# A change to a kernel

A Trainium2 kernel in raw Bass. Each change is traced through the code before it is run; then its result is given, and at the end why.

## The inputs

The reference program's inputs, by name, type and shape:

~~~text
x: float32 [16, 256, 512]
ctx_2048: float32 [16, 256, 512]
mask_BxS2_ik0: int32 [16, 256]
mask_BxS2_bf1: bool [16, 256]
L0_xattn_q_w: float32 [512, 512]
L0_xattn_q_b: float32 [512]
L0_xattn_kv_w: float32 [512, 1024]
L0_xattn_kv_b: float32 [1024]
L0_xattn_out_w: float32 [512, 512]
L0_xattn_out_b: float32 [512]
L0_xattn_postnorm_w: float32 [512]
L0_xattn_mlp_w1: float32 [512, 2048]
L0_xattn_mlp_b1: float32 [2048]
L0_xattn_mlp_w2: float32 [2048, 512]
L0_xattn_mlp_b2: float32 [512]
L1_xattn_Wq: float32 [512, 512]
L1_xattn_Wk: float32 [512, 512]
L1_xattn_Wv: float32 [512, 512]
L1_xattn_Wo: float32 [512, 512]
L1_xattn_ln_gamma: float32 [512]
L1_xattn_ln_beta: float32 [512]
L1_xattn_gate: float32 [1]
~~~

## The kernel

This version passes the check below. Parts that the changes do not touch are left out, as marked.

~~~python
import concourse.bass as bass
from concourse import mybir
import itertools
from contextlib import ExitStack
F32 = mybir.dt.float32
F32R = mybir.dt.float32r
ALU = mybir.AluOpType
ACT = mybir.ActivationFunctionType
AXIS_X = mybir.AxisListType.X
P = 128
B = 16
S = 256
D = 512
FB = D // P
HEADS = 16
DH = D // HEADS
HG = P // DH
QT = S // P
HIDDEN = 4 * D
MB = HIDDEN // P
SPLIT = 3
MASK_ROW = SPLIT * DH
SHIFT_ROW = MASK_ROW + 1
ROWS_MAX = SHIFT_ROW
ROWS_ALL = SHIFT_ROW + 2
MASKED = -1.0e30
RMS_EPS = 1e-6
LN_EPS = 1e-5
CHUNK = 512
# ... lines 30 to 32 left out
def f32(ap):
    return ap.bitcast(F32)
# ... lines 35 to 47 left out
def unit_stage(room, u):
    return room[:, 2 * (u % 2), :].rearrange("p (f n) -> p f n", f=FB)
class MlpParts:
    def __init__(self, room, arena, feats, hidden_ps, norm_w_col, given):
        self.room, self.arena, self.feats, self.hidden_ps = room, arena, feats, hidden_ps
        self.norm_w_col, self.given = norm_w_col, given
        self.norm = room[:, 1, :].rearrange("p (f s) -> p f s", f=FB)
    def w1_part(self, u, part, which):
        quarter = UNITS[u][1]
        return self.arena[which][:, part, CHUNK * quarter:CHUNK * (quarter + 1)]
    def w1_high(self, act, u, part):
        act.wait_ge(self.given[f"raw_loaded{u % 2}"], 16 * (u // 2 + 1))
        act.activation(self.w1_part(u, part, 0), unit_stage(self.room, u)[:, part, :], ACT.Identity,
                       scale=self.norm_w_col[:, part:part + 1]).then_inc(self.given["w_high"], 1)
    def w1_low(self, dve, u, part):
        dve.wait_ge(self.given["w_high"], FB * u + part + 1)
# ... lines 64 to 69 stand in the diff
        act.activation(self.feats[0][:, f, :], self.norm[:, f, :], ACT.Copy).then_inc(self.given["norm_high"], 1)
    def norm_low(self, dve, c, f):
        dve.wait_ge(self.given["norm_high"], FB * c + f + 1)
        dve.tensor_tensor(self.feats[1][:, f, :], self.norm[:, f, :], f32(self.feats[0][:, f, :]), ALU.subtract
                          ).then_inc(self.given["norm_low"], 1)
    def up(self, pe, c, m):
        for f in range(FB):
            if isinstance(c, int) and c == 0 and m % FB == 0:
                pe.wait_ge(self.given["w_low"], FB * UNITS.index((1, m // FB)) + f + 1)
            if m == 0:
                pe.wait_ge(self.given["norm_low"], FB * c + f + 1)
            n = product(pe, self.hidden_ps[:, m % 4, :], [w[:, f, P * m:P * (m + 1)] for w in self.arena],
                        [t[:, f, :] for t in self.feats], f == 0, f == FB - 1)
# ... lines 83 to 89 stand in the diff
    def make_constants(self, pool):
        pool.memset(self.vec["half_power"][:, :], -0.5)
        pool.memset(self.vec["eps"][:, :], LN_EPS).then_inc(self.given["ln_const_made"], 1)
    def norm_stats(self, dve):
        stat, ln_stats = self.vec["stat"], self.vec["ln_stats"]
# ... lines 95 to 103 left out
    def norm_scale(self, dve):
        stat = self.vec["stat"]
# ... lines 106 to 143 left out
def attention_layer(nc, layer, query_src, key_src, mask_src, weights, vectors, residual_src,
                    mask_rows, result, room, given, norm_room, ident, arena, feats, banks, vec=None,
                    source_stored=None, load_ahead=None, ahead=None):
    first = layer == 0
    KEYS = 2 * S if first else S
# ... lines 149 to 153 left out
    PROBS = 5
    PSTEPS = FB * KB
    NT, NK, NQ = FB, FB, (FB // 2 if first else 0)
    ITEMS = NT + NK + NQ
    HALF = HEADS // 2
    HALVES = 2
    GROUPS = FB // HALVES
    WIDTH = S + KEYS
# ... lines 162 to 164 left out
    STACK_DMAS = HG * 4 + 1
# ... lines 166 to 169 left out
    MIXED = NT + NK - 1
    SLOT = [("share", 0)] + [("v", t) for t in range(PLAIN_V)] + [("item", k) for k in range(MIXED)]
# ... lines 172 to 178 stand in the diff
    TURN_SLOT = AFTER_T
    NORM_SLOT = AFTER_T
# ... lines 181 to 191 left out
    ctx = ExitStack()
    with ctx:
        def sb(name, shape, dt=F32):
            return ctx.enter_context(nc.sbuf_tensor(f"l{layer}_{name}", shape, dt))
        def sem(name):
            return given[name] if name in given else ctx.enter_context(nc.semaphore(f"l{layer}_{name}"))
# ... lines 198 to 204 left out
        BUFFERS = [1, 1] if first else [2, 1]
        stacks = [[sb(f"stack{half}_{n}", [ROWS_ALL, HALF, WIDTH], F32R) for n in range(BUFFERS[half])]
# ... lines 207 to 220 left out
        o_norm = sb("o_norm", [P, 2, S])
        oT = [sb(f"oT_{p}", [P, FB, S], F32R) for p in "hl"]
        rows = sb("rows", [P, QT, D])
        if first:
            half_power = sb("half_power", [P, 1])
            eps = sb("eps", [P, QT])
            per_row = sb("per_row", [P, QT])
            stat = sb("stat", [P, QT, 8])
            nT = inv_sum
            squares = nT[:, :, :].rearrange("p (t a) s -> p t (a s)", t=QT)
            bq, bk, bv = (sb(n, [P, FB]) for n in ("bq", "bk", "bv"))
            bo = sb("bo", [P, D])
            mask_raw = probs[PROBS - 1][0:B, 0:S].bitcast(mybir.dt.int32)
            mask_tile = probs[PROBS - 1][0:B, S:S + KEYS]
# ... lines 235 to 246 stand in the diff
        raw_loaded = [sem(f"raw_loaded{n}") for n in range(2)]
        w_turned, w_high, w_low = sem("w_turned"), sem("w_high"), sem("w_low")
        vec_loaded, mask_loaded, mask_made, mask_stored, any_loaded, ones_late_made = (
            sem(n) for n in ("vec_loaded", "mask_loaded", "mask_made", "mask_stored", "any_loaded", "ones_late_made"))
        setup_step = sem("setup_step")
        tokens_loaded, item_done, high_done, low_done, part_done = (
            sem(n) for n in ("tokens_loaded", "item_done", "high_done", "low_done", "part_done"))
        v_shared, v_done, v_copied, v_late_copied = sem("v_shared"), sem("v_done"), sem("v_copied"), sem("v_late_copied")
        ln_step, stats_done, ln_rstd_done, ln_scaled, ln_done = (
            sem(n) for n in ("ln_step", "stats_done", "ln_rstd_done", "ln_scaled", "ln_done"))
        stack_loaded = [sem(f"stack_loaded{h}") for h in range(HALVES)]
        scores_done, max_done, sum_done, shift_made, shift_turned, shift_copied = (
# ... lines 259 to 264 left out
        out_done, rows_loaded, rows_biased, rows_done = (
            sem(n) for n in ("out_done", "rows_loaded", "rows_biased", "rows_done"))
        mean_sq_done, mean_done, rstd_step, rstd_done, norm_done, norm_turned, nT_done, stored = (
# ... lines 268 to 271 left out
        if first:
# ... lines 273 to 281 left out
            for u, w, scale in ((3, wq, SCALE), (2, wo, 1.0)):
                src = stage[u % 2].rearrange("p (f n) -> p f n", f=FB)
                for c in range(2):
                    part = slice(2 * c, 2 * c + 2)
# ... lines 286 to 308 left out
        def steps_of(slot, a):
            at_first = isinstance(a, int) and a == 0
            counts, begun = (STEPS_AT_FIRST, 0) if at_first else (STEPS_IN_SLOT, AHEAD)
# ... lines 312 to 316 left out
        def sums_later(slot):
            kind, n = SLOT[slot]
            return (kind == "item" and n < NT) or (kind == "share" and not first)
        def kind_of(slot, p, a):
            if not 0 <= slot < SLOTS:
                return None, None
            kind, n = SLOT[slot]
            return (kind, n) if (p if kind == "item" else a) is not None else (None, n)
        def vectors_to_load():
            def column(vec):
                return vec.rearrange("(f p) -> p f", p=P)
            if first:
                kvb = vectors["kv_b"].rearrange("(f p two) -> p f two", p=P, two=2)
# ... lines 330 to 337 stand in the diff
            sp.dma_start(tokens[:, 0:QT, :], x_view[b]).then_inc(tokens_loaded, 16)
            sp.dma_start(tokens[:, QT:2 * QT, :], c_view[b]).then_inc(tokens_loaded, 16)
        def stack_of(parity):
            return [buffers[parity % len(buffers)] for buffers in stacks]
# ... lines 342 to 360 left out
        block = ctx.enter_context(nc.Block())
        @block.sync
        def _(sp):
            def load_raw(u):
                sp.dma_start(raw_view(u), raw[u]).then_inc(raw_loaded[u % 2], 16)
            if first:
# ... lines 367 to 374 stand in the diff
            if first:
                sp.dma_start(mask_raw, mask_src).then_inc(mask_loaded, 16)
# ... lines 377 to 389 stand in the diff
                    at_least(sp, norm_turned if first else stored, a if first else 16 * a)
                    sp.dma_start(rows[:, :, :], res_view[a]).then_inc(rows_loaded, 16)
                if p is not None and not (isinstance(p, int) and (p == B - 1 or (not first and p == 0))):
                    sp.wait_ge(item_done, ITEMS * p + NT)
                    load_tokens(sp, p + 1)
                def load_shift(half):
                    sp.wait_ge(shift_copied, HALVES * a + half + 1)
                    for part in range(2):
                        sp.dma_start(
                            f32(stack[half][SHIFT_ROW + part:SHIFT_ROW + part + 1, :, Q_COLS]),
                            f32(shiftT[HALF * part:HALF * (part + 1), half:half + 1, :]),
# ... lines 401 to 406 stand in the diff
                        sp.wait_ge(low_done, lows_of(p, half))
# ... lines 408 to 413 stand in the diff
                if first and prev is not None:
                    sp.wait_ge(nT_done, prev + 1)
                    sp.dma_start(result[prev], nT[:, :, :]).then_inc(stored, 16)
                if not first and a is not None and p is not None:
                    load_stack(0, range(0, 1))
# ... lines 419 to 428 stand in the diff
                            sp.wait_ge(shifted_done, PSTEPS * a + PSTEPS // HALVES * (half + 1))
                        load_stack(half, range(HG) if first or a is None or half else range(1, HG))
                if a is not None and not first:
                    sp.wait_ge(rows_done, QT * (a + 1))
                    sp.dma_start(out_view[a], rows[:, :, :]).then_inc(stored, 16)
# ... lines 434 to 441 left out
                    iteration(2 * i + 1, 2 * i, 2 * i - 1, 1)
                iteration(B - 2, B - 3, B - 4, 0)
# ... lines 444 to 450 stand in the diff
                sp.wait_ge(stored, 16 * B)
        @block.gpsimd
        def _(pool):
            if first:
                make_identity(pool, ident, ident_made)
# ... lines 456 to 470 left out
            def ln_rstd(b):
                pool.wait_ge(stats_done, b + 1)
                for t in range(QT):
                    pool.tensor_tensor(stat[:, t, 1:2], stat[:, t, 1:2], eps[:, 0:1], ALU.add).then_inc(rstd_step, 1)
                pool.wait_ge(rstd_step, QT * (b + 1))
# ... lines 476 to 481 stand in the diff
                n.then_inc(ln_scaled, 1)
                pool.wait_ge(ln_scaled, b + 1)
                for t in range(QT):
# ... lines 485 to 490 stand in the diff
                    for t in range(QT):
                        n = pool.tensor_tensor(rows[:, t, :], rows[:, t, :], bo[:, :], ALU.add)
                    n.then_inc(rows_biased, 1)
                    pool.wait_ge(mean_sq_done, a + 1)
                    pool.tensor_tensor(stat[:, :, 0], stat[:, :, 0], per_row[:, :], ALU.mult).then_inc(mean_done, 1)
# ... lines 496 to 498 left out
                    for t in range(QT):
                        n = pool.tensor_tensor(stat[:, t, 2:3], stat[:, t, 1:2], half_power[:, 0:1], ALU.pow)
                    n.then_inc(rstd_done, 1)
                    if isinstance(a, int) and a == B - 1:
                        return
                    pool.wait_ge(rstd_done, a + 1)
                    pool.tensor_tensor(stat[:, :, 4], stat[:, :, 2], eps[:, :], ALU.add)
# ... lines 506 to 521 stand in the diff
                pool.wait_ge(ones_late_made, 1)
            pool.wait_ge(ones_made, 2)
# ... lines 524 to 529 left out
        def _(act):
            def split_high(n):
                u, src, (high, _low), scale = split_ops[n]
                if first:
                    act.wait_ge(raw_loaded[u % 2], 16 * (u // 2 + 1))
                else:
# ... lines 536 to 547 stand in the diff
                if k < NT:
                    if not isinstance(b, int) or b > 0:
                        if k < FB - 1:
                            act.wait_ge(v_shared, (FB - 1) * (b - 1) + k + 1)
                        else:
                            act.wait_ge(v_done, KB * b)
# ... lines 554 to 631 left out
            def second_pass_of_four_keys(p, a):
# ... lines 633 to 655 left out
                exps(a, 12)
                exps(a, 13)
# ... lines 658 to 671 stand in the diff
            def iteration(p, a, prev):
                if first and prev is not None:
                    square_rows(prev)
                for slot in range(SLOTS + 1):
                    kind, n = kind_of(slot - 1, p, a)
# ... lines 677 to 681 left out
                    kind, n = kind_of(slot, p, a)
# ... lines 683 to 701 left out
            for kind, n in FIRST:
                if kind == "split":
                    split_high(n)
                else:
# ... lines 706 to 713 left out
                    if not first and n in (NT + 1, NT + 2):
                        act.wait_ge(low_done, NT + GROUPS)
                        move_stack(act, stack_of(0), 0, FIRST_OF_ACT[0][n - NT - 1], range(SPLIT))
            iteration(1, 0, None)
            with act.Fori(2, B) as i:
                iteration(i, i - 1, i - 2)
# ... lines 720 to 739 stand in the diff
                dve.scalar_tensor_tensor(low, src, scale, f32(high), ALU.mult, ALU.subtract).then_inc(w_low, 1)
            def vectors_ready():
                if first:
                    dve.wait_ge(vec_loaded, 16 * VECTORS)
                    dve.tensor_scalar(bq[:, :], bq[:, :], SCALE, None, ALU.mult).then_inc(setup_step, 1)
                    dve.wait_ge(setup_step, 1)
# ... lines 746 to 761 left out
            def layer_norm_stats(b):
                dve.wait_ge(tokens_loaded, 32 * (b + 1))
                for t in range(QT):
                    n = dve.bn_stats(ln_stats[:, t, :], tokens[:, QT + t, :])
                n.then_inc(ln_step, 1)
                dve.wait_ge(ln_step, 2 * b + 1)
                dve.memset(stat[:, :, 3:4], 0.0)
                for t in range(QT):
                    n = dve.bn_aggr(stat[:, t, 0:2], ln_stats[:, t, :])
                n.then_inc(stats_done, 1)
# ... lines 772 to 830 left out
            def finish(a):
                dve.wait_ge(out_done, a + 1)
                if not first:
                    dve.wait_ge(rows_loaded, 16 * (a + 1))
                    for t in range(QT):
                        dve.scalar_tensor_tensor(rows[:, t, :], item_ps[t][:, :], gate_b[:, bass.ds(a, 1)],
                                                 rows[:, t, :], ALU.mult, ALU.add).then_inc(rows_done, 1)
                    return
                dve.wait_ge(rows_biased, a + 1)
                for t in range(QT):
                    dve.tensor_tensor(rows[:, t, :], item_ps[t][:, :], rows[:, t, :], ALU.add).then_inc(rows_done, 1)
# ... lines 842 to 855 left out
            def iteration(p, a, prev):
                for slot in range(SLOTS + 1):
                    steps = steps_of(slot, a) if a is not None and slot < SLOTS else []
                    kind, n = kind_of(slot, p, a)
# ... lines 860 to 871 left out
                    kind, n = kind_of(slot - 1, p, a)
# ... lines 873 to 882 left out
                norm_next = not first and p is not None and not (isinstance(p, int) and p == B - 1)
                if first:
# ... lines 885 to 896 stand in the diff
                        low(p, MIXED)
                    o_low(a, 0)
                    normalise(a, 1)
                    if norm_next:
                        layer_norm_stats(p + 1)
                    o_low(a, 1)
                    if norm_next:
# ... lines 904 to 927 stand in the diff
                else:
                    if n == NT:
                        if first:
                            make_mask()
# ... lines 932 to 934 left out
            with dve.Fori(2, B - 1) as i:
                iteration(i, i - 1, i - 2)
# ... lines 937 to 946 stand in the diff
            pe.wait_ge(ident_made, 2)
            def turn_weights(n):
                u, ps, _parts, _scale = split_ops[n]
                pe.wait_ge(raw_loaded[u % 2], 16 * (u // 2 + 1))
                if n >= RING:
                    pe.wait_ge(w_low, n - RING + 1)
# ... lines 953 to 960 left out
            def item(b, a, k, step=None):
# ... lines 962 to 977 left out
                else:
                    g = k - NT
                    if not first:
                        parts = [(wq, g), (wk, g)]
                    elif g < NK:
                        parts = [(wk, g)]
                    else:
                        parts = [(wq, 2 * (g - NK)), (wq, 2 * (g - NK) + 1)]
# ... lines 986 to 1235 left out
            if first:
# ... lines 1237 to 1239 left out
                ahead.parts.up(pe, 0, 2)
def unit_source(w1, w2, u):
    which, quarter = UNITS[u]
    if which == 1:
# ... lines 1244 to 1251 stand in the diff
    def load_first(self, sp):
        self.load_unit(sp, 0)
        for e in range(CHUNK // S):
            sp.dma_start(self.parts.norm[:, :, S * e:S * (e + 1)], self.nT[e]
                         ).then_inc(self.parts.given["norm_loaded"], 16)
        self.load_unit(sp, 1)
# ... lines 1258 to 1269 stand in the diff
            sp.dma_start(room[:, 2 * n, :].rearrange("p (f n) -> p f n", f=FB), w.rearrange("(f p) n -> p f n", p=P)
                         ).then_inc(given[f"raw_loaded{n}"], 16)
    def load_late_weights(sp):
        for n, w in ((0, wv), (1, wo)):
            sp.wait_ge(given["w_turned"], FB * (n + 1))
            sp.dma_start(room[:, 2 * n, :].rearrange("p (f n) -> p f n", f=FB), w.rearrange("(f p) n -> p f n", p=P)
                         ).then_inc(given[f"raw_loaded{n}"], 16)
    def load_tokens(sp, b):
        tokens = room[:, 1, :].rearrange("p (t d) -> p t d", t=2 * QT)
        if b:
            sp.wait_ge(given["item_done"], FB)
        for n, src in enumerate((x, context)):
# ... lines 1282 to 1288 stand in the diff
    LAG = 2
    LAG_AT_FIRST = 5
    HBUF = 3
    LAST = CHUNKS - 1
    parts = begun.parts
    room = parts.room
# ... lines 1295 to 1298 left out
    ctx = ExitStack()
    with ctx:
        def sb(name, shape, dt=F32):
            return ctx.enter_context(nc.sbuf_tensor(f"mlp_{name}", shape, dt))
        def sem(name):
            return given[name] if name in given else ctx.enter_context(nc.semaphore(f"mlp_{name}"))
        w2_sb = [sb(f"w2_{p}", [P, MB, D], F32R) for p in "hl"]
# ... lines 1306 to 1313 stand in the diff
        w_high, w_low, vec_loaded = (sem(n) for n in ("w_high", "w_low", "vec_loaded"))
        norm_loaded, norm_high, norm_low = sem("norm_loaded"), sem("norm_high"), sem("norm_low")
        up_done, gelu_done, hidden_low, down_done = (
            sem(n) for n in ("up_done", "gelu_done", "hidden_low", "down_done"))
        rows_loaded, rows_biased, rows_done, stored = (
            sem(n) for n in ("rows_loaded", "rows_biased", "rows_done", "stored"))
# ... lines 1320 to 1325 left out
        def _(sp):
            def load_norm(c):
                at_least(sp, norm_low, FB * c)
                for e in range(PAIR):
                    sp.dma_start(norm[:, :, S * e:S * (e + 1)], nT_view[c, e]).then_inc(norm_loaded, 16)
            def load_rows(c):
                at_least(sp, stored, 16 * TT * c)
                sp.dma_start(rows[:, :, :], x_view[c]).then_inc(rows_loaded, 16)
            def store(c):
# ... lines 1335 to 1349 stand in the diff
                store(c - 1)
                load_rows(c)
            sp.wait_ge(w_low, FB * len(UNITS))
# ... lines 1353 to 1358 stand in the diff
        @block.gpsimd
        def _(pool):
            ahead.make_constants(pool)
            pool.wait_ge(vec_loaded, 32)
            with pool.Fori(0, CHUNKS) as c:
# ... lines 1364 to 1366 left out
            stat, gamma, beta = (ahead.vec[n] for n in ("stat", "gamma", "beta"))
# ... lines 1368 to 1374 left out
                n = pool.tensor_tensor(stat[:, t, 2:3], stat[:, t, 1:2], ahead.vec["half_power"][:, 0:1], ALU.pow)
# ... lines 1376 to 1386 left out
        def _(act):
# ... lines 1388 to 1418 left out
            gelu(LAST, MB - 1)
            for n in range(3):
                ahead.weight_high(act, n)
# ... lines 1422 to 1427 stand in the diff
                for part in range(FB):
                    if UNITS[u][0] == 1:
                        parts.w1_low(dve, u, part)
                    else:
                        dve.wait_ge(w_high, FB * u + part + 1)
# ... lines 1433 to 1441 left out
            def finish(c):
                dve.wait_ge(down_done, MB * c + MB)
                dve.wait_ge(rows_biased, TT * c + TT)
                for t in range(TT):
                    dve.tensor_tensor(rows[:, t, :], sum_ps[t][:, :], rows[:, t, :], ALU.add).then_inc(rows_done, 1)
# ... lines 1447 to 1451 left out
            finish(0)
            with dve.Fori(1, LAST) as c:
                for m in range(MB):
                    low(c, m)
                norm_low_parts(c + 1)
# ... lines 1457 to 1462 stand in the diff
                    ahead.norm_scale(dve)
            for k in range(3):
                ahead.token_low(dve, k)
            low(LAST, MB - 1)
            for n in range(3):
                ahead.weight_low(dve, n)
# ... lines 1469 to 1475 stand in the diff
                if m >= 4:
                    pe.wait_ge(gelu_done, MB * c + m - 3)
                parts.up(pe, c, m)
            def down(c, m):
                if isinstance(c, int) and c == 0:
                    pe.wait_ge(w_low, FB * UNITS.index((2, m // QUARTER)) + m % QUARTER + 1)
                pe.wait_ge(hidden_low, MB * c + m + 1)
                for t in range(TT):
                    if m == 0:
# ... lines 1485 to 1491 stand in the diff
                        up(c, m)
                    if m >= LAG:
                        down(c, m - LAG)
            for m in range(UPS_AHEAD, MB + LAG_AT_FIRST):
                if m < MB:
# ... lines 1497 to 1515 left out
            for n in range(3, 6):
                pe.wait_ge(ahead.given["w_low"], n - 2)
                ahead.weight_turn(pe, n)
            pe.wait_ge(ahead.given["low_done"], FB)
            ahead.weight_turn(pe, 6)
# ... lines 1521 to 1526 stand in the diff
    mask_rows0 = nc.dram_tensor("mask_rows0", [B, 2 * S], F32).ap()
    mask_rows1 = nc.dram_tensor("mask_rows1", [B, S], F32).ap()
    with ExitStack() as ctx:
        def sem(name):
            return ctx.enter_context(nc.semaphore(name))
        room = ctx.enter_context(nc.sbuf_tensor("room", [P, 3, FB * CHUNK], F32))
        norm_room = ctx.enter_context(nc.sbuf_tensor("norm_room", [P, FB, S], F32))
        ident = ctx.enter_context(nc.sbuf_tensor("ident", [P, P], F32))
        norm_w = ctx.enter_context(nc.sbuf_tensor("norm_w", [P, FB], F32))
        arena = [ctx.enter_context(nc.sbuf_tensor(f"weights_{p}", [P, FB, HIDDEN], F32R)) for p in "hl"]
        feats = [ctx.enter_context(nc.sbuf_tensor(f"feats_{p}", [P, FB, CHUNK], F32R)) for p in "hl"]
        banks = ([ctx.enter_context(nc.psum_tensor(f"item_ps{n}", [P, D], F32)) for n in range(2)],
                 ctx.enter_context(nc.psum_tensor("score_ps", [P, 4, 512], F32)),
                 [ctx.enter_context(nc.psum_tensor(f"o_ps{n}", [P, D], F32)) for n in range(2)])
# ... lines 1541 to 1552 stand in the diff
            {"q_b": t["L0_xattn_q_b"], "kv_b": t["L0_xattn_kv_b"], "out_b": t["L0_xattn_out_b"],
             "post_w": t["L0_xattn_postnorm_w"], "norm_w": norm_w},
            t["x"], mask_rows0, nT, room, {"stored": norm_stored, "ident_made": ident_made}, norm_room, ident,
            arena, feats, banks, load_ahead=begun.load_first, ahead=begun)
# ... lines 1557 to 1575 stand in the diff
          "L0_xattn_kv_b", "L0_xattn_out_w", "L0_xattn_out_b", "L0_xattn_postnorm_w", "L0_xattn_mlp_w1",
          "L0_xattn_mlp_b1", "L0_xattn_mlp_w2", "L0_xattn_mlp_b2", "L1_xattn_Wq", "L1_xattn_Wk", "L1_xattn_Wv",
          "L1_xattn_Wo", "L1_xattn_ln_gamma", "L1_xattn_ln_beta", "L1_xattn_gate"]
# ... lines 1579 to 1594 left out
~~~

## The check

Each version is built for the chip and then run in the instruction-level simulator with its race detector on. The run must end, and the outputs must be finite and agree with the reference within bounds. A version can fail by a data race, a semaphore race, a deadlock, NaN or inf, wrong values, a read of memory that it has not written, or a refusal by the build. The simulator fills memory that was never written with NaN and refuses most reads of bytes that still belong to an earlier tile.

## Change 1, to the kernel above

~~~diff
--- before.py
+++ after.py
@@ -64,6 +64,13 @@
         dve.scalar_tensor_tensor(self.w1_part(u, part, 1), unit_stage(self.room, u)[:, part, :],
                                  self.norm_w_col[:, part:part + 1], f32(self.w1_part(u, part, 0)),
                                  ALU.mult, ALU.subtract).then_inc(self.given["w_low"], 1)
+    def first_w1_high(self, pool, u, part):
+        pool.wait_ge(self.given[f"raw_loaded{u % 2}"], 16)
+        pool.tensor_scalar(self.w1_part(u, part, 0), unit_stage(self.room, u)[:, part, :],
+                           self.norm_w_col[:, part:part + 1], None, ALU.mult).then_inc(self.given["w_high"], 1)
+    def first_norm_high(self, pool, f):
+        pool.wait_ge(self.given["norm_loaded"], 16 * (CHUNK // S))
+        pool.tensor_copy(self.feats[0][:, f, :], self.norm[:, f, :]).then_inc(self.given["norm_high"], 1)
     def norm_high(self, act, c, f):
         act.wait_ge(self.given["norm_loaded"], 16 * (CHUNK // S) * c + 16 * (CHUNK // S))
         at_least(act, self.given["up_done"], MB * c)
@@ -83,7 +90,8 @@
         n.then_inc(self.given["up_done"], 1)
 class Layer1Parts:
     BANK = [0, 1, 2, 0, 1, 2, 3, 0]
-    def __init__(self, room, arena, feats, turn_ps, ident, vec, given):
+    def __init__(self, room, arena, feats, turn_ps, ident, vec, given, gate, mask, mask_rows):
+        self.gate, self.mask, self.mask_rows = gate, mask, mask_rows
         self.room, self.arena, self.feats, self.turn_ps, self.ident = room, arena, feats, turn_ps, ident
         self.vec, self.given = vec, given
         self.tokens = room[:, 1, :].rearrange("p (t d) -> p t d", t=2 * QT)
@@ -172,7 +180,7 @@
     SLOTS = len(SLOT)
     RUN = 4
     AHEAD = RING
-    STEPS_AT_FIRST = [0, 0, 0, 2, 2, 2, 2, 8, 8, 8] if first else [0, 0, 2, 3, 3, 3, 3, 2]
+    STEPS_AT_FIRST = [0, 0, 0, 2, 2, 2, 2, 8, 8, 8] if first else [2, 2, 2, 2, 2, 2, 2, 2]
     STEPS_IN_SLOT = [3, 5, 5, 1, 1, 1, 1, 4, 4, 3] if first else [1, 1, 1, 1, 0, 3, 3, 2]
     AFTER_T = SLOT.index(("item", NT))
     V_AHEAD = 1 if first else 2
@@ -235,12 +243,8 @@
         else:
             gamma, beta, ln_stats = vec["gamma"], vec["beta"], vec["ln_stats"]
             half_power, eps, stat = vec["half_power"], vec["eps"], vec["stat"]
-            gate = sb("gate", [P, 1])
-            tanh_gate = sb("tanh_gate", [P, 1])
-            eps_exp = sb("eps_exp", [P, 1])
+            tanh_gate = vec["tanh_gate"]
             any_key, any_inv, gate_b = (sb(n, [P, B]) for n in ("any_key", "any_inv", "gate_b"))
-            mask_raw = o_norm[0:B, 0, :].bitcast(mybir.dt.uint8)[:, 0:S]
-            mask_tile = o_norm[0:B, 1, 0:KEYS]
             mask_all = probs[PROBS - 1].bitcast(mybir.dt.uint8).rearrange("p (b s) -> p b s", b=B)
         item_ps, score_ps, o_ps = banks
         ident_made, const_made, ones_made = sem("ident_made"), sem("const_made"), sem("ones_made")
@@ -330,8 +334,8 @@
                 return [(bq[:, :], column(vectors["q_b"])), (bk[:, :], kvb[:, :, 0]), (bv[:, :], kvb[:, :, 1]),
                         (vectors["norm_w"][:, :], column(vectors["post_w"])),
                         (bo[:, :], vectors["out_b"].partition_broadcast(P))]
-            return [(gate[:, :], vectors["gate"].partition_broadcast(P))]
-        VECTORS = 5 if first else 1
+            return []
+        VECTORS = 5
         CONSTS_AT_FIRST = 2 if first else 0
         CONSTS = CONSTS_AT_FIRST + 4
         def load_tokens(sp, b):
@@ -367,8 +371,6 @@
                 load_tokens(sp, 0)
                 load_raw(0)
                 load_raw(1)
-            if not first:
-                sp.dma_start(mask_raw, mask_src).then_inc(mask_loaded, 16)
             with nc.allow_non_contiguous_dma(reason="per-feature vectors, once"):
                 for dst, src in vectors_to_load():
                     sp.dma_start(dst, src).then_inc(vec_loaded, 16)
@@ -377,13 +379,12 @@
                 for u in (3, 2):
                     sp.wait_ge(w_low, last_op_of[u - 2] + 1)
                     load_raw(u)
-            sp.wait_ge(mask_made, 1)
-            sp.dma_start(mask_rows, mask_tile).then_inc(mask_stored, 16)
-            if not first:
+                sp.wait_ge(mask_made, 1)
+                sp.dma_start(mask_rows, mask_tile).then_inc(mask_stored, 16)
+            else:
                 sp.dma_start(mask_all, mask_src.partition_broadcast(P)).then_inc(any_loaded, 16)
                 sp.wait_ge(source_stored[0], source_stored[1])
             sp.wait_ge(mask_stored, 16)
-            sp.wait_ge(ones_made, 2)
             def iteration(p, a, prev, parity):
                 stack, next_stack = stack_of(parity + 1), stack_of(parity)
                 def load_rows():
@@ -401,6 +402,8 @@
                         ).then_inc(shift_loaded[half], 16)
                 def load_stack(half, parts):
                     if 0 in parts:
+                        if isinstance(p, int) and p == 0:
+                            sp.wait_ge(ones_made, 2 if first else half + 1)
                         if not first and isinstance(p, int) and p == 1:
                             sp.wait_ge(ones_late_made, 1)
                         load_mask(sp, next_stack, p, half)
@@ -408,6 +411,11 @@
                     for j in parts:
                         if a is not None or j not in FIRST_OF_ACT[half]:
                             move_stack(sp, next_stack, half, j, range(SPLIT))
+                if p is None and load_ahead is not None:
+                    for half in range(HALVES):
+                        sp.wait_ge(stack_loaded[half], 16 * STACK_DMAS * B)
+                    sp.wait_ge(stored, 16 * 2)
+                    load_ahead(sp)
                 if a is not None:
                     load_shift(0)
                     load_rows()
@@ -419,10 +427,9 @@
                 if a is not None:
                     load_shift(1)
                 if p is None and load_ahead is not None:
-                    for half in range(HALVES):
-                        sp.wait_ge(stack_loaded[half], 16 * STACK_DMAS * B)
-                    sp.wait_ge(stored, 16 * 2)
-                    load_ahead(sp)
+                    ahead.load_later(sp)
+                    with nc.allow_non_contiguous_dma(reason="a per-feature vector, once"):
+                        ahead.load_vectors(sp)
                 if p is not None:
                     for half in range(HALVES):
                         if a is not None and (first or half):
@@ -444,7 +451,6 @@
             iteration(B - 1, B - 2, B - 3, 1)
             iteration(None, B - 1, B - 2, 0)
             if first:
-                ahead.load_later(sp)
                 sp.wait_ge(nT_done, B)
                 sp.dma_start(result[B - 1], nT[:, :, :]).then_inc(stored, 16)
             else:
@@ -476,6 +482,7 @@
                 for t in range(QT):
                     n = pool.tensor_tensor(stat[:, t, 2:3], stat[:, t, 1:2], half_power[:, 0:1], ALU.pow)
                 n.then_inc(ln_rstd_done, 1)
+            def ln_affine(b):
                 pool.wait_ge(ln_step, 2 * (b + 1))
                 for t in range(QT):
                     n = pool.tensor_tensor(tokens[:, QT + t, :], tokens[:, QT + t, :], gamma[:, :], ALU.mult)
@@ -485,6 +492,8 @@
                     n = pool.tensor_tensor(tokens[:, QT + t, :], tokens[:, QT + t, :], beta[:, :], ALU.add)
                 n.then_inc(ln_done, 1)
             def iteration(p, a):
+                if first and p is None:
+                    ahead.highs(pool)
                 if first and a is not None:
                     pool.wait_ge(rows_loaded, 16 * (a + 1))
                     pool.wait_ge(pv_done, PSTEPS * a + RUN)
@@ -506,16 +515,22 @@
                     for t in range(QT):
                         n = pool.tensor_scalar(rows[:, t, :], rows[:, t, :], stat[:, t, 2:3], None, ALU.mult)
                     n.then_inc(norm_done, 1)
-                if not first and p is not None and not (isinstance(p, int) and p == B - 1):
+                if not first and p is not None and not (isinstance(p, int) and p in (0, B - 1)):
                     ln_rstd(p + 1)
+                    ln_affine(p + 1)
             if first:
                 make_spread()
                 pool.wait_ge(const_made, CONSTS)
                 pool.memset(f32(stacks[1][0][MASK_ROW:ROWS_ALL, :, :]), 1.0).then_inc(ones_made, 1)
                 pool.wait_ge(vec_loaded, 16 * VECTORS)
             else:
-                pool.memset(f32(stacks[1][0][MASK_ROW:ROWS_ALL, :, :]), 1.0).then_inc(ones_made, 1)
-                pool.wait_ge(ones_made, 2)
+                for half in range(HALVES):
+                    pool.memset(f32(stacks[half][0][MASK_ROW:ROWS_ALL, :, :]), 1.0).then_inc(ones_made, 1)
+                    pool.wait_ge(ones_made, half + 1)
+                    if half == 0:
+                        ln_rstd(1)
+                ln_affine(1)
+                pool.wait_ge(ln_done, 2)
                 make_spread()
                 pool.wait_ge(const_made, CONSTS)
                 pool.memset(f32(stacks[0][1][MASK_ROW:ROWS_ALL, :, :]), 1.0).then_inc(ones_late_made, 1)
@@ -536,12 +551,9 @@
                     act.wait_ge(w_turned, n + 1)
                 act.activation(high, src, ACT.Copy, scale=scale).then_inc(w_high, 1)
             def vectors_ready():
-                act.wait_ge(vec_loaded, 16 * VECTORS)
                 if first:
+                    act.wait_ge(vec_loaded, 16 * VECTORS)
                     act.wait_ge(setup_step, 1)
-                else:
-                    act.activation(tanh_gate[:, :], gate[:, :], ACT.Tanh).then_inc(setup_step, 1)
-                    act.activation(eps_exp[:, :], half_power[:, :], ACT.Exp)
             def high(b, k):
                 act.wait_ge(item_done, ITEMS * b + k + 1)
                 ps, done = item_ps[k % 2], ITEMS * b + k + 1
@@ -658,14 +670,7 @@
                 exps(a, 14)
                 o_high(a, 2)
                 exps(a, 15)
-                if p is None:
-                    ahead.first_high(act, 0)
                 o_high(a, 3)
-                if p is None:
-                    for f in range(1, FB):
-                        ahead.first_high(act, f)
-                    for part in range(2):
-                        ahead.parts.w1_high(act, 1, part)
                 if p is not None:
                     for k in range(AHEAD):
                         step_sum(p, k)
@@ -720,20 +725,14 @@
             iteration(None, B - 1, B - 2)
             if first:
                 square_rows(B - 1)
-                for part in range(2, FB):
-                    ahead.parts.w1_high(act, 1, part)
                 act.activation(row_sum[:, 0, 0:1], half_power[:, :], ACT.Gelu_apprx_tanh)
         @block.vector
         def _(dve):
             def make_mask():
                 dve.wait_ge(mask_loaded, 16)
-                if first:
-                    dve.memset(mask_tile[:, 0:S], 0.0)
-                    dve.tensor_scalar(mask_tile[:, S:2 * S], mask_raw, 0.0, MASKED, ALU.is_equal, ALU.mult
-                                      ).then_inc(mask_made, 1)
-                else:
-                    dve.tensor_scalar(mask_tile, mask_raw, 0.0, MASKED, ALU.is_equal, ALU.mult
-                                      ).then_inc(mask_made, 1)
+                dve.memset(mask_tile[:, 0:S], 0.0)
+                dve.tensor_scalar(mask_tile[:, S:2 * S], mask_raw, 0.0, MASKED, ALU.is_equal, ALU.mult
+                                  ).then_inc(mask_made, 1)
             def split_low(n):
                 _u, src, (high, low), scale = split_ops[n]
                 dve.wait_ge(w_high, n + 1)
@@ -885,12 +884,20 @@
                     if p is not None:
                         low(p, MIXED)
                         low(p, MIXED + 1)
+                    else:
+                        ahead.first_lows(dve)
                     normalise(a, 0)
                     o_low(a, 0)
                     if p is not None:
                         low(p, MIXED + 2)
+                    else:
+                        for part in range(2):
+                            ahead.parts.w1_low(dve, 1, part)
                     normalise(a, 1)
                     o_low(a, 1)
+                    if p is None:
+                        for part in range(2, FB):
+                            ahead.parts.w1_low(dve, 1, part)
                 else:
                     normalise(a, 0)
                     if p is not None:
@@ -904,24 +911,18 @@
                         layer_norm(p + 1)
                 normalise(a, 2)
                 o_low(a, 2)
-                if first and p is None:
-                    ahead.first_low(dve, 0)
                 normalise(a, 3)
                 o_low(a, 3)
-                if first and p is None:
-                    for f in range(1, FB):
-                        ahead.first_low(dve, f)
                 if p is not None:
                     for k in range(AHEAD):
                         step_max(p, k)
                 finish(a)
-            if not first:
-                make_mask()
-            dve.memset(f32(stacks[0][0][MASK_ROW:ROWS_ALL, :, :]), 1.0).then_inc(ones_made, 1)
+            if first:
+                dve.memset(f32(stacks[0][0][MASK_ROW:ROWS_ALL, :, :]), 1.0).then_inc(ones_made, 1)
+            else:
+                layer_norm_stats(1)
             for kind, n in FIRST:
-                if not first and (kind, n) == ("item", NT + 2):
-                    layer_norm_stats(1)
-                if not first and (kind, n) == ("item", NT + 3):
+                if not first and (kind, n) == ("item", NT + 1):
                     layer_norm(1)
                 if kind == "split":
                     split_low(n)
@@ -937,10 +938,7 @@
             iteration(B - 1, B - 2, B - 3)
             iteration(None, B - 1, B - 2)
             if first:
-                for part in range(FB - 1):
-                    ahead.parts.w1_low(dve, 1, part)
                 scale_rows(B - 1)
-                ahead.parts.w1_low(dve, 1, FB - 1)
                 copy_norm(B - 1)
         @block.tensor
         def _(pe):
@@ -1244,8 +1242,8 @@
         return w1.rearrange("(f p) (q n) -> q p f n", p=P, n=CHUNK)[quarter]
     return w2.rearrange("(q m p) n -> q p m n", m=FB, p=P)[quarter]
 class MlpBeginning:
-    def __init__(self, parts, nT, w1, w2):
-        self.parts, self.nT, self.w1, self.w2 = parts, nT, w1, w2
+    def __init__(self, parts, nT, w1, w2, vectors):
+        self.parts, self.nT, self.w1, self.w2, self.vectors = parts, nT, w1, w2, vectors
     def load_unit(self, sp, u):
         sp.dma_start(unit_stage(self.parts.room, u), unit_source(self.w1, self.w2, u)
                      ).then_inc(self.parts.given[f"raw_loaded{u % 2}"], 16)
@@ -1258,12 +1256,22 @@
     def load_later(self, sp):
         sp.wait_ge(self.parts.given["w_low"], FB)
         self.load_unit(sp, 2)
-    def first_high(self, act, f):
-        self.parts.w1_high(act, 0, f)
-        self.parts.norm_high(act, 0, f)
-    def first_low(self, dve, f):
-        self.parts.w1_low(dve, 0, f)
-        self.parts.norm_low(dve, 0, f)
+    def load_vectors(self, sp):
+        b1_col, b1, b2_row, b2 = self.vectors
+        sp.dma_start(b1_col[:, :], b1.rearrange("(m p) -> p m", p=P)).then_inc(self.parts.given["vec_loaded"], 16)
+        sp.dma_start(b2_row[:, :], b2.partition_broadcast(P)).then_inc(self.parts.given["vec_loaded"], 16)
+    def highs(self, pool):
+        for f in range(FB):
+            self.parts.first_w1_high(pool, 0, f)
+        for f in range(FB):
+            self.parts.first_norm_high(pool, f)
+        for f in range(FB):
+            self.parts.first_w1_high(pool, 1, f)
+    def first_lows(self, dve):
+        for f in range(FB):
+            self.parts.w1_low(dve, 0, f)
+        for f in range(FB):
+            self.parts.norm_low(dve, 0, f)
 def layer1_first_loads(room, given, x, context, wq, wk, wv, wo):
     def load_weights(sp):
         for n, w in ((0, wq), (1, wk)):
@@ -1282,7 +1290,7 @@
             sp.dma_start(tokens[:, QT * n:QT * (n + 1), :], src[b].rearrange("(t p) d -> p t d", p=P)
                          ).then_inc(given["tokens_loaded"], 16)
     return load_weights, load_late_weights, load_tokens
-def mlp(nc, nT, x, b1, b2, x1, begun, banks, rows, given, nT_stored, loads_ahead, ahead, ln_vectors):
+def mlp(nc, nT, x, x1, begun, banks, rows, given, nT_stored, loads_ahead, ahead, ln_vectors):
     CHUNKS = B * S // CHUNK
     PAIR = CHUNK // S
     TT = CHUNK // P
@@ -1306,8 +1314,10 @@
         norm = parts.norm
         hidden = sb("hidden", [P, HBUF, CHUNK])
         hidden_p = [sb(f"hidden_{p}", [P, HBUF, CHUNK], F32R) for p in "hl"]
-        b1_col = sb("b1_col", [P, MB])
-        b2_row = sb("b2_row", [P, D])
+        b1_col, _b1, b2_row, _b2 = begun.vectors
+        mask_raw = sb("mask_raw", [B, S], mybir.dt.uint8)
+        mask_tile = sb("mask_tile", [B, S])
+        mask_loaded, mask_made, sum_done = sem("mask_loaded"), sem("mask_made"), sem("sum_done")
         item_ps, hidden_ps, o_ps = banks
         sum_ps = item_ps + o_ps
         raw_loaded = [sem(f"raw_loaded{n}") for n in range(2)]
@@ -1335,15 +1345,14 @@
                 for t in range(TT):
                     sp.wait_ge(rows_done, TT * c + t + 1)
                     sp.dma_start(x1_view[c, :, t, :], rows[:, t, :]).then_inc(stored, 16)
-            with nc.allow_non_contiguous_dma(reason="a per-feature vector, once"):
-                sp.dma_start(b1_col[:, :], b1.rearrange("(m p) -> p m", p=P)).then_inc(vec_loaded, 16)
-            sp.dma_start(b2_row[:, :], b2.partition_broadcast(P)).then_inc(vec_loaded, 16)
             load_rows(0)
             for dst, src in ln_vectors:
                 sp.dma_start(dst, src).then_inc(ahead.given["ln_vec_loaded"], 16)
             for u in range(3, len(UNITS)):
                 sp.wait_ge(w_low, FB * (u - 1))
                 begun.load_unit(sp, u)
+            sp.dma_start(ahead.vec["gate"][:, :], ahead.gate.partition_broadcast(P)).then_inc(ahead.given["gate_loaded"], 16)
+            sp.dma_start(mask_raw[:, :], ahead.mask).then_inc(mask_loaded, 16)
             sp.wait_ge(nT_stored, 16 * B)
             with sp.Fori(1, CHUNKS) as c:
                 load_norm(c)
@@ -1353,6 +1362,8 @@
             load_weights_ahead(sp)
             sp.wait_ge(norm_low, FB * CHUNKS)
             load_tokens_ahead(sp, 0)
+            sp.wait_ge(mask_made, 1)
+            sp.dma_start(ahead.mask_rows, mask_tile[:, :]).then_inc(ahead.given["mask_stored"], 16)
             load_tokens_ahead(sp, 1)
             load_late_weights_ahead(sp)
             store(LAST)
@@ -1422,6 +1433,10 @@
             ahead.token_high(act, 3)
             for n in range(3, 2 * FB):
                 ahead.weight_high(act, n)
+            act.wait_ge(ahead.given["gate_loaded"], 16)
+            act.activation(ahead.vec["tanh_gate"][:, :], ahead.vec["gate"][:, :], ACT.Tanh
+                           ).then_inc(ahead.given["setup_step"], 1)
+            act.activation(ahead.vec["eps_exp"][:, :], ahead.vec["half_power"][:, :], ACT.Exp)
         @block.vector
         def _(dve):
             def split_low(u):
@@ -1457,6 +1472,10 @@
                 finish(c)
             for m in range(MB - 1):
                 low(LAST, m)
+                if m == 2:
+                    dve.wait_ge(mask_loaded, 16)
+                    dve.tensor_scalar(mask_tile[:, :], mask_raw[:, :], 0.0, MASKED, ALU.is_equal, ALU.mult
+                                      ).then_inc(mask_made, 1)
                 if m == 4:
                     ahead.norm_stats(dve)
                 if m == 8:
@@ -1469,7 +1488,10 @@
             ahead.token_low(dve, 3)
             for n in range(3, 2 * FB):
                 ahead.weight_low(dve, n)
-            finish(LAST)
+            dve.wait_ge(rows_biased, TT * CHUNKS)
+            for t in range(TT):
+                dve.wait_ge(sum_done, t + 1)
+                dve.tensor_tensor(rows[:, t, :], sum_ps[t][:, :], rows[:, t, :], ALU.add).then_inc(rows_done, 1)
         @block.tensor
         def _(pe):
             def up(c, m):
@@ -1485,7 +1507,10 @@
                         at_least(pe, rows_done, TT * c)
                     n = product(pe, sum_ps[t][:, :], [h[:, m % HBUF, P * t:P * (t + 1)] for h in hidden_p],
                                 [w[:, m, :] for w in w2_sb], m == 0, m == MB - 1)
-                n.then_inc(down_done, 1)
+                    if isinstance(c, int) and c == LAST and m == MB - 1:
+                        n.then_inc(sum_done, 1)
+                if not (isinstance(c, int) and c == LAST and m == MB - 1):
+                    n.then_inc(down_done, 1)
             def chunk(c):
                 for m in range(MB + LAG):
                     if m < MB:
@@ -1521,6 +1546,9 @@
             pe.wait_ge(ahead.given["w_low"], 4)
             ahead.weight_turn(pe, 7)
             down(LAST, MB - 1)
+            pe.wait_ge(ahead.given["w_low"], 2 * FB)
+            for _n in range(14):
+                pe.transpose(hidden_ps[:, 3, 0:P], ahead.ident[:, :], ahead.ident[:, :])
 def build(nc, t, out):
     nT = nc.dram_tensor("norm_transposed", [B, P, FB, S], F32).ap()
     x1 = nc.dram_tensor("layer0_result", [B, S, D], F32).ap()
@@ -1541,12 +1569,17 @@
         ident_made = sem("ident_made")
         norm_stored, x1_stored = sem("norm_stored"), sem("x1_stored")
         mlp_given = {name: sem(f"mlp_{name}") for name in (
-            "raw_loaded0", "raw_loaded1", "norm_loaded", "w_high", "w_low", "norm_high", "norm_low", "up_done")}
+            "raw_loaded0", "raw_loaded1", "norm_loaded", "w_high", "w_low", "norm_high", "norm_low", "up_done",
+            "vec_loaded")}
         layer1_given = {name: sem(f"l1_{name}") for name in (
             "raw_loaded0", "raw_loaded1", "tokens_loaded", "w_turned", "w_high", "w_low", "item_done", "high_done",
-            "low_done", "ln_step", "stats_done", "rstd_step", "ln_rstd_done", "ln_scaled", "ln_done")}
+            "low_done", "ln_step", "stats_done", "rstd_step", "ln_rstd_done", "ln_scaled", "ln_done", "setup_step",
+            "mask_stored")}
+        b1_col = ctx.enter_context(nc.sbuf_tensor("b1_col", [P, MB], F32))
+        b2_row = ctx.enter_context(nc.sbuf_tensor("b2_row", [P, D], F32))
         begun = MlpBeginning(MlpParts(room, arena, feats, banks[1], norm_w, mlp_given), nT,
-                             t["L0_xattn_mlp_w1"], t["L0_xattn_mlp_w2"])
+                             t["L0_xattn_mlp_w1"], t["L0_xattn_mlp_w2"],
+                             (b1_col, t["L0_xattn_mlp_b1"], b2_row, t["L0_xattn_mlp_b2"]))
         attention_layer(
             nc, 0, t["x"], t["ctx_2048"], t["mask_BxS2_ik0"],
             {"q": t["L0_xattn_q_w"], "kv": t["L0_xattn_kv_w"], "o": t["L0_xattn_out_w"]},
@@ -1557,19 +1590,20 @@
         rows = ctx.enter_context(nc.sbuf_tensor("rows", [P, CHUNK // P, D], F32))
         vec = {name: ctx.enter_context(nc.sbuf_tensor(f"ln_{name}", shape, F32)) for name, shape in (
             ("gamma", [P, D]), ("beta", [P, D]), ("ln_stats", [P, QT, 6]), ("half_power", [P, 1]), ("eps", [P, QT]),
-            ("stat", [P, QT, 8]))}
+            ("stat", [P, QT, 8]), ("gate", [P, 1]), ("tanh_gate", [P, 1]), ("eps_exp", [P, 1]))}
         loads_ahead = layer1_first_loads(
             room, layer1_given, x1, t["ctx_2048"], t["L1_xattn_Wq"], t["L1_xattn_Wk"], t["L1_xattn_Wv"], t["L1_xattn_Wo"])
         layer1_ahead = Layer1Parts(room, arena, feats, banks[1], ident, vec, {
-            **layer1_given, **{name: sem(f"l1_{name}") for name in ("ln_const_made", "ln_vec_loaded")}})
-        mlp(nc, nT, t["x"], t["L0_xattn_mlp_b1"], t["L0_xattn_mlp_b2"], x1, begun, banks, rows,
+            **layer1_given, **{name: sem(f"l1_{name}") for name in ("ln_const_made", "ln_vec_loaded", "gate_loaded")}},
+            t["L1_xattn_gate"], t["mask_BxS2_bf1"], mask_rows1)
+        mlp(nc, nT, t["x"], x1, begun, banks, rows,
             {**mlp_given, "stored": x1_stored}, norm_stored, loads_ahead, layer1_ahead,
             [(vec["gamma"][:, :], t["L1_xattn_ln_gamma"].partition_broadcast(P)),
              (vec["beta"][:, :], t["L1_xattn_ln_beta"].partition_broadcast(P))])
         attention_layer(
             nc, 1, x1, t["ctx_2048"], t["mask_BxS2_bf1"],
             {"q": t["L1_xattn_Wq"], "k": t["L1_xattn_Wk"], "v": t["L1_xattn_Wv"], "o": t["L1_xattn_Wo"]},
-            {"gate": t["L1_xattn_gate"]},
+            {},
             x1, mask_rows1, out, room, {**layer1_given, "ident_made": ident_made}, norm_room, ident, arena, feats, banks, vec,
             source_stored=(x1_stored, 16 * (CHUNK // P) * (B * S // CHUNK)))
 INPUTS = ["x", "ctx_2048", "mask_BxS2_ik0", "mask_BxS2_bf1", "L0_xattn_q_w", "L0_xattn_q_b", "L0_xattn_kv_w",
~~~

### Trace

1. Hunks in order.
- `first_w1_high`, `first_norm_high`: Pool writes `arena[0]` and `feats[0]`, incrementing mlp `w_high`, `norm_high`.
- `Layer1Parts` gains gate, mask, mask_rows.
- `STEPS_AT_FIRST` changes for layer 1. `gate`, `tanh_gate`, `eps_exp` and the mask tiles leave layer 1.
- Sync: layer-1 mask load and store leave. The `ones_made` wait moves into `load_stack`. `load_ahead` moves before `load_shift(0)`; `load_later` and `load_vectors` follow `load_shift(1)`.
- Pool: `ln_rstd` is split from `ln_affine`, `highs` opens layer 0's last iteration, and layer 1's setup is reordered.
- ACT loses `first_high` and `w1_high(1)`. DVE lows move earlier in the last iteration.
- mlp: vectors preloaded, mask made, gate tanh, `sum_done`, 14 transposes into `hidden_ps` bank 3.
- `build`: new given semaphores, `b1_col`, `b2_row`, vec entries.

2. `STEPS_AT_FIRST`, layer 1: the old sum is 0+0+2+3+3+3+3+2 = 16, the new one 8*2 = 16. Sixteen heads, `exps(a, 15)` last. The count holds.

3. Does any operand break an engine rule? `first_w1_high` reads `room` and `norm_w` and writes `arena`, all `sbuf_tensor`; `first_norm_high` reads `room` and writes `feats`, also SBUF. The Trainium skill's PSUM page bars GpSimd from PSUM only, so placement is legal. `norm_w` is loaded under layer 0's `vec_loaded`, on which Pool waits `16 * VECTORS` = 80. The Trainium skill does not say how Pool rounds into F32R.

4. Is there a cycle in layer 0's last iteration? Sync waits for `stack_loaded` at `16 * STACK_DMAS * B` and `stored` at 32, both fed by earlier iterations, then loads units 0, 1 and the norm. Pool waits `raw_loaded0` at 16, `norm_loaded` at 32, `raw_loaded1` at 16. It raises `w_high` to 4, `norm_high` to 4, `w_high` to 8. DVE `first_lows` waits 1..4 on each, then `w1_low(1, ..)` waits 5..8. `load_later` waits `w_low` at 4. All are met; no cycle appears.

5. Unit 2 goes over unit 0 in `room[:, 0, :]`. `w_low` at 4 comes after DVE read the stage and, through `w_high`, after Pool did. That reuse is closed.

6. Who still reads `feats[0]` when Pool's copy runs? `Layer1Parts` takes `feats` for its `token_high`/`token_low` work, and `attention_layer` takes `feats` as well. Its shape `[P, FB, 512]` fits the 2*S transposed tokens of layer 0. The assignment inside the layer is left out, so this identification is an inference.

7. When are the transposed tokens last read? ACT's `high(b, k)` for `k < NT` waits `v_shared` at `(FB - 1) * (b - 1) + k + 1`, or `v_done` at `KB * b`, before refilling them. So V products of batch b-1 read them, and these run in iteration (b, b-1): `SLOT` opens with `("share", 0)` and `("v", t)`, and `kind_of` gates both on `a`. `STEPS_IN_SLOT` has 10 entries and `MIXED` = 7, so `PLAIN_V` = 2. For `iteration(None, 15, 14)` PE therefore runs V products of batch 15 in slots 0, 1, 2 of that very iteration, with 3, 5 and 5 score steps placed beside them.

8. What orders Pool's write after those reads? `iteration(None, 15)` on Pool begins with `ahead.highs(pool)`. Before `tensor_copy(self.feats[0]...)` it holds only `raw_loaded0` >= 16 and `norm_loaded` >= 32. Pool's `pv_done` wait, which would imply V of batch 15, comes after `highs`. Pool's earlier waits concern a = 14.

9. Could Sync carry that order? `load_ahead` now precedes `load_shift(0)`. `stack_loaded` at 16*STACK_DMAS*16 implies that batch 15's stacks arrived, which depends on `low_done` of its Q and K items and on `shifted_done` of batch 14. `stored` >= 32 concerns results 0 and 1. None needs `v_shared` at 48 or `v_done` at 64. Before the change, `load_ahead` stood after `load_shift(1)`, and ACT wrote `feats[0]` only after `o_high(a, 2)`, which trails batch 15's probability-times-V work. Both orders have gone with the move.

10. Do the lows repeat it? `norm_low` writes `feats[1]` from `first_lows(dve)` just before `normalise(a, 0)`. DVE has by then handled slots of a = 15, and its V work in the omitted lines may order this. The Pool write has no such predecessor. Engines run independently and meet only through semaphores, as the Trainium skill's architecture overview says.

11. A first, middle and last trip of `highs`: f = 0, 1, 2, 3 copy `feats[0][:, f, :]`, each after four `first_w1_high` calls. PE's slot 0 may have been issued by then, while slots 1 and 2 depend on softmax steps. Nothing holds the copy back for them. The arena writes raise the same question for quarters 0 and 1; the mapping of wq, wk, wv and wo is left out.

12. mlp tail. `down(7, 15)` increments `sum_done` four times, and DVE waits 1..4 on distinct banks `item_ps`, `o_ps`. `down_done` stays at 127; its printed waiter at 128, `finish(LAST)`, was removed. The 14 transposes wait `w_low` >= 8, after DVE's last read of bank 3 from weight 6, so PSUM access is ordered.

13. Layer 1 start. `ones_made` goes 1, 2 on Pool, and sync waits `half + 1`. `ln_rstd(1)` waits `stats_done` 2 from `layer_norm_stats(1)`; `ln_affine(1)` waits `ln_step` 4 from `layer_norm(1)`, now at item NT+1. `mask_stored` 16 comes from the mlp block, and its source waits `mask_made`. `tanh_gate` is written after `gate_loaded` 16, with `setup_step` carrying it onward. `vec_loaded` reaches 32 in layer 0 and mlp's Pool waits for it. These agree.

14. Weighing: the strongest finding is Pool's `first_norm_high` over `feats[0]` while PE may still read batch 15's transposed tokens. It rests on the inferred use of `feats`, though ACT's `v_shared`/`v_done` guards support it. Wrong values could follow, but the race detector would speak first. The forecast is a data race in layer 0's last iteration; the remaining doubt lies in the omitted lines.

Verdict before the run: it fails with a data race (chance of passing: 36 in 100).

### Result

The version failed with a data race.

~~~text
RaceCondition: Single-core race (core 0)
WRITE(feats_h) without proper synchronization with prior op READ(feats_h) which is PE instruction #5514, but this WRITE is only synchronized with PE instructions through #5511.
Prior Instruction I-3085 :  PE Matmult out=[dt.float32@o_ps1_set:[[512, 128], [1, 512]]] in=[dt.float32r@weights_h_set+1024:[[8192, 128], [1, 512]], dt.float32r@feats_h_set+384:[[2048, 128], [1, 128]]] start_tensor_calc=False stop_tensor_calc=False tile_size=(128, 128) tile_position=(0, 0)  update:S[l0_v_shared]++1
Current Instruction I-392 :  PL TensorCopy wait:S[mlp_norm_loaded]>=32 out=[dt.float32r@feats_h_set:[[2048, 128], [1, 512]]] in=[dt.float32@room_set+2048:[[6144, 128], [1, 512]]]  update:S[mlp_norm_high]++1
~~~

## Trying a fix

Steps 7 and 8 found it: the `TensorCopy` waiting `mlp_norm_loaded` >= 32 is `first_norm_high`; PE #5514, raising `l0_v_shared`, reads `feats_h`, beyond Pool's #5511. Pool must wait for `v_done` at `KB * (a + 1)`, 64; `norm_high` then orders the `feats[1]` writes too.

~~~diff
--- before.py
+++ after.py
@@ -494,4 +494,5 @@
             def iteration(p, a):
                 if first and p is None:
+                    pool.wait_ge(v_done, KB * (a + 1))
                     ahead.highs(pool)
                 if first and a is not None:
~~~

The count of 64 should cover all of batch 15's V products, the last readers of `feats` in layer 0, and DVE inherits that order through `norm_high`. The new risk is a cycle, but Pool's old first steps already waited for `pv_done`, and DVE reaches `first_lows` only after its slots, so none is likely. The greater doubt is a later fault in the `mlp` tail or the start of layer 1, which this stop hid. Chance of passing: 80 in 100.

The patched version failed with a data race.

~~~text
RaceCondition: Serialization hazard (Pool instruction with Q7 core 6 writing SBUF partitions 96-111 then Pool instruction with Q7 core 0 writing SBUF partitions 96-111): the earlier instruction is Pool instruction #229 and engine Pool is only synchronized with Pool instructions through #227 when the current instruction issues; two Q7 cores both reading, or both writing, the same 16 SBUF partitions at the same time can corrupt data and hang the Pool engine (seen on trn2 hardware). Make the Pool engine wait for the earlier instruction's completion before it issues the current one.
Earlier instruction:
I-6016 :  PL TensorTensor out=[dt.float32@ln_stat_set+10:[[16, 128], [1, 1]]] in=[dt.float32@ln_stat_set+9:[[16, 128], [1, 1]], dt.float32@ln_half_power_set:[[1, 128], [1, 1]]] op=AluOpType.pow  update:S[l1_ln_rstd_done]++1
Current instruction:
[cut]
~~~

### A second try, on top of the first

The run gets past the `feats_h` race; another fault it hid now shows. The message is cut before its current instruction. The earlier one, Pool #229, is the last `pow` of `ln_rstd(1)`: it writes `stat` on 128 partitions, so core 6 has 96-111, and raises `l1_ln_rstd_done`. Pool is synchronized only through #227, by the `rstd_step` wait. The next Pool instruction in the code is the `half` 1 `memset` from `MASK_ROW` = 96, whose core 0 counts from partition 96. The change set this off by putting `ln_rstd(1)` between the two memsets. Pool must wait for that `pow` first. Counting batch 0 in the mlp, likely in left-out lines as `rstd_step` implies, the count is 2. The other `stacks` memsets likely have waits on both sides.

~~~diff
--- before.py
+++ after.py
@@ -531,4 +531,5 @@
                     if half == 0:
                         ln_rstd(1)
+                        pool.wait_ge(ln_rstd_done, 2)
                 ln_affine(1)
                 pool.wait_ge(ln_done, 2)
~~~

The wait covers both `pow` instructions, since the increment sits on the last and the first, at the same partitions, runs on the same cores. The count of 2 is the risk: if the mlp does not raise `ln_rstd_done` once for batch 0, Pool stops there. Nothing before that `pow` waits on the second memset, so no cycle is seen. A further hidden fault in layer 1 remains possible, yet passing is more likely. Chance of passing: 81 in 100.

The patched version passed the check.

The passing run supports waiting for `v_done` at 64 and for `ln_rstd_done` at 2; no run tested the 64 without the 2 to a pass, and it was not run on a chip. Both counts lean on left-out lines; the second try's "waits on both sides" also guesses at what precedes layer 1's `half` 0 memset. The patch cures both faults. Its first wait also holds back unit 0's `first_w1_high` copies, which the first message does not ask for; the same wait just before the first `first_norm_high` would still order the `feats` writes.

## Why change 1 failed

By the first message and the code, a write to `feats[0]` must follow PE's last read of it; here Pool's waits for the incoming data do not imply that. Before the change, ACT wrote it in `first_high(act, 0)`, after `exps(a, 15)`, likely behind batch 15's V products.

The second message gives its own rule: where two Q7 cores would both read, or both write, the same 16 SBUF partitions at the same time, Pool must wait for the earlier instruction's completion before it issues the later one. Before the change, `ln_rstd(1)` ran in Pool's `iteration`, after the waits on `ones_made` and `ones_late_made`, so each setup memset had finished by then.

On a chip the copy can replace batch 15's tokens before PE reads them, giving wrong V values (not run).

The trace in hindsight. The forecast was right. Steps 7 to 9 decided it. Step 2 cites `exps(a, 15)` for layer 1, but the printed `exps(a, 15)` stands in code that called `ahead.first_high`, and layer 1 is given no `ahead`; only the equal sums of 16 support that count. Step 6 inferred from unseen lines that `feats[0]` holds the transposed tokens; the first message confirms that PE reads it in a product that raises `l0_v_shared`, though it names no batch. Step 9's account of the old protection also leans on omitted lines. Step 10's doubt about `feats[1]` is closed in the patched version, because `norm_low` waits for `norm_high`, which Pool raises only after `v_done` 64. Step 11's doubt about the arena was not reported: the failing version's unit 0 `first_w1_high` calls come before the copy at which the first run stopped. Step 13 ends with "These agree" but checks only that each wait is met: it misses that nothing made Pool wait between the last `pow` of `ln_rstd(1)` and the `half` 1 memset. The second message, though its current instruction is cut, and the passing run together show that a wait there is needed.

To carry over. When a prefetch or split for the next phase moves to another engine or earlier in the last iteration, list the last readers and writers of each overwritten buffer and find what orders the new engine after them, directly or through other waits; a wait for the incoming data does so only if the load itself was ordered after them. When Pool instructions are reordered, also check whether instructions with different start partitions and no wait between them make two Q7 cores both read, or both write, the same 16 partitions.
